# A change to a kernel

A Trainium2 kernel in raw Bass. Each change is traced through the code before it is run; then its result is given, and at the end why.

## The inputs

From the reference program:

~~~python
kernel_name = 'mk_sandwich_d1_jaxref_r4_185ccd'
_drawn_inputs = setup_inputs
def setup_inputs(seed: int=0):
    np.random.seed(seed)
    _w = jnp.asarray
    def _L0_attn_setup():
        import jax, jax.numpy as jnp
        import numpy as np
        EMBED = 1024
        HEADS = 16
        HEAD_DIM = EMBED // HEADS
        ROT = 64
        B, S = (1, 512)
        MASK_VAL = -1000000000.0
        def _rotate_every_two(x):
            r = jnp.stack((x[..., 1::2], x[..., ::2]), axis=-1)
            return r.reshape(x.shape)
        def _fixed_pos_embedding(seq_len, rot_dim):
            inv_freq = 1.0 / 10000.0 ** (jnp.arange(0, rot_dim, 2, dtype=jnp.float32) / rot_dim)
            t = jnp.arange(seq_len, dtype=jnp.float32)
            sinusoid = jnp.einsum('i,j->ij', t, inv_freq)
            return (jnp.sin(sinusoid), jnp.cos(sinusoid))
        def _apply_rotary(x, sin, cos):
            sin = jnp.repeat(sin[None, :, None, :], 2, axis=3)
            cos = jnp.repeat(cos[None, :, None, :], 2, axis=3)
            return x * cos + _rotate_every_two(x) * sin
        key = jax.random.key(seed)
        ks = jax.random.split(key, 5)
        sc = 0.02
        return {'hidden_states': jax.random.normal(ks[0], (B, S, EMBED), jnp.float32), 'Wq': jax.random.normal(ks[1], (EMBED, EMBED), jnp.float32) * sc, 'Wk': jax.random.normal(ks[2], (EMBED, EMBED), jnp.float32) * sc, 'Wv': jax.random.normal(ks[3], (EMBED, EMBED), jnp.float32) * sc, 'Wo': jax.random.normal(ks[4], (EMBED, EMBED), jnp.float32) * sc}
    _L0_attn_in = _L0_attn_setup()
    def _L0_ffn_setup():
        import jax, jax.numpy as jnp
        import numpy as np
        ALPHA = 32
        R = 16
        SCALING = ALPHA / R
        key = jax.random.key(seed)
        k1, k2, k3, k4 = jax.random.split(key, 4)
        B_, S, D = (4, 512, 1024)
        H, r, O = (8, R, 1024)
        x = jax.random.normal(k1, (B_, S, D), dtype=jnp.float32)
        A = jax.random.normal(k2, (H, r, D), dtype=jnp.float32) * 0.02
        Bm = jax.random.normal(k3, (H, O, r), dtype=jnp.float32) * 0.02
        Wr = jax.random.normal(k4, (H, D), dtype=jnp.float32) * 0.02
        br = jnp.zeros((H,), dtype=jnp.float32)
        return {'x': x, 'A': A, 'B': Bm, 'Wr': Wr, 'br': br}
    _L0_ffn_in = _L0_ffn_setup()
    _d = {'L0_attn_hidden_states': _L0_attn_in['hidden_states'], 'L0_attn_Wq': _L0_attn_in['Wq'], 'L0_attn_Wk': _L0_attn_in['Wk'], 'L0_attn_Wv': _L0_attn_in['Wv'], 'L0_attn_Wo': _L0_attn_in['Wo'], 'L0_ffn_A': _L0_ffn_in['A'], 'L0_ffn_B': _L0_ffn_in['B'], 'L0_ffn_Wr': _L0_ffn_in['Wr'], 'L0_ffn_br': _L0_ffn_in['br']}
    _x0 = _d['L0_attn_hidden_states']
    _d['L0_attn_hidden_states'] = jax.random.normal(jax.random.fold_in(jax.random.key(seed), 1), (4, 512, 1024), dtype=_x0.dtype)
    del _x0
    return _d
def setup_inputs(seed=0):
    import zlib
    import numpy as np
    out = dict(_drawn_inputs(seed))
    spreads = {'L0_ffn_br': (0.0, 0.1)}
    factors = {}
    for name, (base, spread) in spreads.items():
        noise = np.random.default_rng([zlib.crc32(name.encode()), seed]).standard_normal(out[name].shape)
        drawn = base * np.exp(spread * noise) if base else spread * noise
        out[name] = jnp.asarray(drawn.astype(out[name].dtype))
    for name, factor in factors.items():
        out[name] = (out[name] * factor).astype(out[name].dtype)
    return out
~~~

## The kernel

This version passes the check below. Parts that the changes do not touch are left out, as marked.

~~~python
from contextlib import ExitStack
import concourse.bass as bass
from concourse import mybir
F32 = mybir.dt.float32
F32R = mybir.dt.float32r
ALU = mybir.AluOpType
ACT = mybir.ActivationFunctionType
AX = mybir.AxisListType
P = 128
EMBED = 1024
SEQ = 512
BATCHES = 4
HEADS = 16
DH = EMBED // HEADS
TOKENS = BATCHES * SEQ
KC = EMBED // P
PAIRS = HEADS // 2
QT = SEQ // P
STEPS = 2 * QT
HALVES = 2
# ... lines 21 to 27 stand in the diff
HR = EXPERTS * RANK
# ... lines 29 to 42 left out
WO_AT = {STEPS * WO_EARLY + 4: 0} | {WO_SLOT + s: c for s, c in ((4, 1), (9, 2), (10, 3), (12, 4), (13, 5), (16, 6), (17, 7))}
WO_POOL_AT = {STEPS * WO_EARLY + 6: 0} | {WO_SLOT + s: c for s, c in ((6, 1), (9, 2), (10, 3), (13, 4), (16, 5), (17, 6), (18, 7))}
# ... lines 45 to 51 stand in the diff
        def sb(stack, name, shape, dt=F32):
            return stack.enter_context(nc.sbuf_tensor(name, shape, dt))
        def sem(name):
            return ctx.enter_context(nc.semaphore(name))
        bank = [ctx.enter_context(nc.psum_tensor(f"bank{i}", [P, 512], F32)) for i in range(8)]
        grp_ps = bank[0:2]
        sc_ps = bank[2:4]
        pt_ps = bank[4:6]
        o_ps = bank[6]
        tr_ps = bank[7]
# ... lines 62 to 65 left out
        sL.close()
        big_hi = sb(ctx, "big_hi", [P, 8192], F32R)
# ... lines 68 to 76 stand in the diff
        sA = ExitStack()
        xin = sb(sA, "xin", [P, 2, EMBED])
# ... lines 79 to 86 left out
        ident = sb(ctx, "ident", [P, P])
# ... lines 88 to 104 left out
        sB = ExitStack()
# ... lines 106 to 108 left out
        w_sum = sb(sB, "w_sum", [P, EMBED])
        rope = sb(sB, "rope", [P, SEQ])
# ... lines 111 to 125 stand in the diff
        hold_lo = xn[:, 1, :].rearrange("p (c t) -> p c t", c=KC)
# ... lines 127 to 135 stand in the diff
        br_sb = sb(sC, "br_sb", [P, ARW])
# ... lines 137 to 157 left out
        x1_shifted = sb(sC, "x1_shifted", [P, EMBED])
# ... lines 159 to 165 stand in the diff
        ln_stat = sem("ln_stat")
# ... lines 167 to 170 left out
        tr_done = sem("tr_done")
        tr_hi = sem("tr_hi")
        tr_lo = sem("tr_lo")
        v_hi_done = sem("v_hi_done")
# ... lines 175 to 184 stand in the diff
        qk_hi_done = sem("qk_hi_done")
# ... lines 186 to 195 left out
        pv_done = sem("pv_done")
        olow_done = sem("olow_done")
        osum_done = sem("osum_done")
# ... lines 199 to 247 left out
        def late(count, first):
            return not isinstance(count, int) or count >= first
        def real(u):
            return not isinstance(u, int) or 0 <= u < UNITS
        def trailing(u, s, lag):
            at = s - lag
            a, q = u - 1 + at // STEPS, at % STEPS
            return a, q, STEPS * a + q
        def x_fill(batch, c):
            return CHUNKS * batch + c
        def x_count(u, half, ahead):
# ... lines 259 to 266 stand in the diff
            return u == 1 if isinstance(u, int) and u < 2 else ahead and not (isinstance(u, int) and u == 2 * AHEAD + 1)
        def ahead_tile(u):
            return u + EARLY - 2
        def x_buffer(n):
            if not isinstance(n, int) or n >= EARLY:
                return xin[:, 0, :], x_in[0], 16 * (n - EARLY // 2 - 1)
            if n % 4 in (2, 3):
# ... lines 274 to 280 stand in the diff
                slot(0, 1, half)
# ... lines 282 to 317 left out
        def _(sp):
# ... lines 319 to 325 left out
            def hold_x(n, kept_before):
                sp.wait_ge(tr_lo, kept_before + 2)
                for kept, staged in zip(xT_hold, (hold_hi, hold_lo)):
# ... lines 329 to 346 stand in the diff
                    batch = 2 * half + b
                    sp.dma_start(scratch[2 * pair + h, :, batch * SEQ:(batch + 1) * SEQ],
                                 o_sum[:, h, :]).then_inc(o_out[h], 16)
            def load_wo(c):
                if c == 0:
# ... lines 352 to 360 stand in the diff
                    sp.wait_ge(oT_lo_done, t - 1)
# ... lines 362 to 371 left out
            load_w(0, 0, 0)
# ... lines 373 to 381 stand in the diff
                u = 2 * pair + b + UPH * half
                crossing = isinstance(pair, int) and pair == 0
                stored = (PAIRS - 1, half - 1) if crossing else (pair - 1, half)
# ... lines 385 to 390 stand in the diff
                    load_x(ahead_tile(u) + 1)
# ... lines 392 to 397 left out
                if isinstance(u, int) and u == UNITS - 2:
                    for h in range(2):
                        sp.wait_ge(w_sum_done[h], 2 * PAIRS)
                        sp.wait_ge(o_out[h], 16 * UPH)
                    load_oT(0, 0)
                    load_oT(1, 1)
# ... lines 404 to 411 stand in the diff
                        load_wo(c)
# ... lines 413 to 415 left out
                if isinstance(u, int) and u == UNITS + 1:
                    sp.wait_ge(s_done, STEPS * UNITS)
                    sp.wait_ge(neg_done, STEPS * UNITS)
                    sp.dma_start(ar_raw[:, :, :], ar).then_inc(ffn_in, 16)
# ... lines 420 to 427 stand in the diff
            run_slots(sp, slot)
            sp.wait_ge(pv_done, HEADS * BATCHES)
            for h in range(2):
                sp.wait_ge(o_out[h], 16 * UNITS)
            def turn(t, i):
                more = tiled(t + 2) and not (isinstance(t, int) and t >= TILES - 2)
# ... lines 434 to 458 left out
        def _(pool):
# ... lines 460 to 476 left out
            def w_pairs(m, n):
                pool.wait_ge(w_in[m], 16 * n + 16)
                if m == 1:
                    pool.wait_ge(w_lo_done[0], n + 1)
                elif late(n, 1):
                    pool.wait_ge(w_lo_done[1], n)
                even, odd = w_raw[:, m, 0:EMBED:2], w_raw[:, m, 1:EMBED:2]
                pool.tensor_tensor(w_sum[:, 0:EMBED:2], even, odd, ALU.add)
# ... lines 485 to 508 stand in the diff
                    if isinstance(u, int) and u == UNITS and s in (4, 5):
# ... lines 510 to 512 left out
                    if isinstance(u, int) and u == UNITS + 1 and s == 3:
                        pool.wait_ge(bt_hi_done, 1)
                        pool.tensor_tensor(bt_lo, bt_raw, bt_hi.bitcast(F32), ALU.subtract).then_inc(bt_lo_done, 1)
# ... lines 516 to 557 left out
        def _(act):
# ... lines 559 to 565 left out
            def x_normal(n):
                act.wait_ge(ln_dve, LN_STEPS * (n + 1))
                if isinstance(n, int) and 2 <= n < EARLY:
                    act.wait_ge(tr_done, x_fill((n - 2) // 4, 2 * ((n - 2) % 4) + 1) + 1)
                normal(xn[:, n % 2 if isinstance(n, int) and n < EARLY else 0, :], x_buffer(n)[0]).then_inc(normed, 1)
            def x_chunk(batch, c):
                act.wait_ge(tr_done, x_fill(batch, c) + 1)
# ... lines 573 to 591 stand in the diff
                    n = P * (q % QT + 1)
# ... lines 593 to 596 left out
            def pt_high(u, s):
                a, q, g = trailing(u, s, 3)
                if real(a):
# ... lines 600 to 603 left out
                    act.activation(pT_hi[:, h, 0:i + 1, P * i:P * i + P],
                                   pt_ps[q % 2][:, 0:P * (i + 1)].rearrange("p (j t) -> p j t", j=i + 1),
                                   ACT.Copy).then_inc(pt_hi_done, 1)
            def q_high(u, b):
                act.wait_ge(rot_done, 2 * u + 1)
                if late(u, 2):
                    act.wait_ge(s_done, STEPS * (u - 1))
                for h in range(2):
                    own = slice(DH * h, DH * h + DH)
                    act.activation(q_hl[own, b, h, :], rot[own, :], ACT.Copy).then_inc(qk_hi_done, 1)
            def k_high(u, b, h):
                own, other = slice(DH * h, DH * h + DH), slice(DH * (1 - h), DH * (1 - h) + DH)
# ... lines 616 to 636 stand in the diff
                ln_start(6)
# ... lines 638 to 644 left out
                k_high(0, 0, 1)
# ... lines 646 to 661 stand in the diff
                    if s == 1 and real(u - 2):
                        o_lower(u - 2, 0)
# ... lines 664 to 678 stand in the diff
                    if b == 1 and s == 4 and not (isinstance(u, int) and u >= UNITS - 1):
# ... lines 680 to 689 stand in the diff
                    if isinstance(u, int) and u == UNITS + 1:
# ... lines 691 to 694 left out
                        if s == 3:
                            act.wait_ge(ffn_in, 32)
                            act.activation(ar_hi, ar_raw[:, :, :], ACT.Copy).then_inc(ffn_hi_done, 1)
                            o_lower(u - 2, 1)
                        if s == 4:
# ... lines 700 to 706 stand in the diff
                act.activation(wo_hi[c], wo_raw[c], ACT.Copy).then_inc(wo_hi_done, 1)
            def oT_high(t, i, count):
                act.wait_ge(oT_in[i], count)
                if late(t, 2):
                    act.wait_ge(y_done, t - 1)
                act.activation(oT_hi[:, i, :, :], oT[:, i, :, :], ACT.Copy).then_inc(oT_hi_done, 1)
# ... lines 713 to 729 left out
            for c in range(4, CHUNKS):
# ... lines 731 to 739 stand in the diff
                act.wait_ge(x2t_done, 2 * t + k + 1)
                if late(t, 1) and k == 0:
                    act.wait_ge(low_done, t)
                act.activation(x2T_hi[:, 4 * k:4 * k + 4, :], x2_bank(t, k)[:, :].rearrange("p (c t) -> p c t", c=4),
                               ACT.Copy).then_inc(x2T_hi_done, 1)
            def shift(dst):
                return act.activation(dst, dst, ACT.Identity, bias=nmr_last[:, 0:1], scale=1.0)
            def mixture(t, i):
# ... lines 748 to 757 left out
                else:
                    first = normal(res[:, i, half(0)], e_bank(t, 0)[:, :])
# ... lines 760 to 816 left out
        def _(dve):
# ... lines 818 to 850 left out
            def x_chunk(batch, c):
                dve.wait_ge(tr_hi, x_fill(batch, c) + 1)
                at = (slice(None), batch % 2, slice(4 * (c % 2), 4 * (c % 2) + 4),
# ... lines 854 to 856 left out
            def hold_chunk(u, c, half, ahead):
# ... lines 858 to 860 left out
                at = (slice(None), slice(PART * c, PART * c + PART), slice(None))
# ... lines 862 to 887 left out
            def pt_low(u, s):
                a, q, g = trailing(u, s, 3)
                if real(a):
                    i, h = q % QT, q // QT
                    dve.wait_ge(pt_hi_done, g + 1)
                    at = (slice(None), h, slice(0, i + 1), slice(P * i, P * i + P))
                    dve.tensor_tensor(pT_lo[at], pt_ps[q % 2][:, 0:P * (i + 1)].rearrange("p (j t) -> p j t", j=i + 1),
# ... lines 895 to 905 stand in the diff
                dve.tensor_tensor(q_hl[other, b, h, :], rot[own, :], q_hl[own, b, h, :].bitcast(F32),
                                  ALU.subtract).then_inc(qk_lo_done, 1)
            def k_low(u, b, h):
                own = slice(DH * h, DH * h + DH)
# ... lines 910 to 926 stand in the diff
                rotate(0, 0, 0)
# ... lines 928 to 938 left out
            def slot(pair, b, half, ahead=False):
# ... lines 940 to 944 left out
                for s in range(STEPS):
# ... lines 946 to 951 stand in the diff
                        if s in (4, 5):
# ... lines 953 to 957 left out
                        pt_low(u, s)
# ... lines 959 to 966 stand in the diff
# ... lines 967 to 1049 left out
            x_half(6, 0)
# ... lines 1051 to 1057 stand in the diff
                dve.wait_ge((e0_done, e_done)[k], t + 1)
                half_stats(k, e_bank(t, k)[:, :])
            def e_scale(t, i):
# ... lines 1061 to 1065 left out
                dve.tensor_tensor(nmr[:, :], nm3[:, :], nm1[:, i:i + 1], ALU.add).then_inc(shifted, 1)
# ... lines 1067 to 1178 left out
            dve.scalar_tensor_tensor(out=res[:, 1, half(1)], in0=e_bank(last, 1)[:, :], scalar=rstd_last[:, 0:1],
                                     in1=x1_shifted[:, half(1)], op0=ALU.mult, op1=ALU.add).then_inc(last_sum, 1)
            dve.wait_ge(last_res, 1)
            dve.tensor_tensor(res[:, 1, half(0)], res[:, 1, half(0)], x1_shifted[:, half(0)], ALU.add).then_inc(last_add, 1)
        @block.tensor
        def _(pe):
            def products(dst, terms, first, last):
                for n, (lhsT, rhs) in enumerate(terms):
                    mm = pe.matmul(dst, lhsT, rhs, start=first and n == 0, stop=last and n == len(terms) - 1)
                return mm
# ... lines 1189 to 1195 stand in the diff
                for k in range(4):
                    col = P * (4 * (c % 2) + k)
                    last = pe.transpose(x_bank(batch, c)[:, P * k:P * k + P], xn[:, c // 2 % 2, col:col + P], ident[:, :])
                last.then_inc(tr_done, 1)
            def warm(count):
                for _ in range(count):
                    pe.matmul(grp_ps[1][:, :], q_hl[:, 0, 0, 0:P], q_hl[:, 0, 0, :], start=True, stop=True)
# ... lines 1203 to 1210 stand in the diff
                for k in range(PART):
# ... lines 1212 to 1253 stand in the diff
                    ab = (b + 1 + (s - 1) // STEPS) % 2
# ... lines 1255 to 1279 left out
            def attend(a, b, h):
                if real(a):
                    g = STEPS * a + QT * h + QT - 1
# ... lines 1283 to 1299 stand in the diff
                    if isinstance(t, int) and t == 0:
                        pe.wait_ge(rot_done, 2 * UNITS)
                    pe.wait_ge(oT_hi_done, t + 1)
                    pe.wait_ge(oT_lo_done, t + 1)
                    if isinstance(t, int) and t == 1:
# ... lines 1305 to 1312 stand in the diff
                    if isinstance(t, int) and t == 0 and k == 0:
                        pe.wait_ge(wo_hi_done, c + 1)
                        pe.wait_ge(wo_lo_done, c + 1)
                    cols = slice(512 * k, 512 * k + 512)
# ... lines 1317 to 1322 left out
                    last.then_inc(y0_done, 1)
# ... lines 1324 to 1341 stand in the diff
                        attend(u - 2, b, 1)
# ... lines 1343 to 1356 left out
            for n, count in enumerate((6, 7, 4, 0)):
# ... lines 1358 to 1370 stand in the diff
                elif not (final(t) and k == 1):
                    pe.wait_ge(x2T_hi_done, 2 * t + k)
                    pe.wait_ge(x2T_lo_done, 2 * t + k)
                src = x1_of(t, i)
# ... lines 1375 to 1398 left out
            def experts_half(t, k):
# ... lines 1400 to 1408 left out
                cols = slice(512 * k, 512 * k + 512)
# ... lines 1410 to 1482 left out
    wqkv = np.ascontiguousarray(np.stack([pair_blocks(w) for w in (L0_attn_Wq, L0_attn_Wk, L0_attn_Wv)]))
# ... lines 1484 to 1507 left out
~~~

## The check

Each version is built for the chip and then run in the instruction-level simulator with its race detector on. The run must end, and the outputs must be finite and agree with the reference within bounds. A version can fail by a data race, a semaphore race, a deadlock, NaN or inf, wrong values, a read of memory that it has not written, or a refusal by the build. The simulator fills memory that was never written with NaN and refuses most reads of bytes that still belong to an earlier tile.

## Change 1, to the kernel above

~~~diff
--- before.py
+++ after.py
@@ -21,7 +21,6 @@
 UNITS = PAIRS * BATCHES
 UPH = UNITS // HALVES
 GROUP_MM = 3 * KC
-MM_STEP = 3 * GROUP_MM // STEPS
 TILES = TOKENS // P
 EXPERTS = 8
 RANK = 16
@@ -45,7 +44,8 @@
 EARLY = TILES // 2
 AHEAD = EARLY // 2
 PART = KC // 2
-HOLD_AT = (4, 7)
+HOLD_AT = (1, 3)
+QUAD = 4
 X_BANKS = (4, 5, 6, 7, 2, 3)
 def sandwich_kernel(nc, x, wqkv, wo, ar, bt, br, cos, sin, scratch, out):
     with ExitStack() as ctx:
@@ -68,9 +68,14 @@
         big_lo = sb(ctx, "big_lo", [P, 8192], F32R)
         xT_hi = big_hi[:, :].rearrange("p (b c t) -> p b c t", b=2, c=KC)
         xT_lo = big_lo[:, :].rearrange("p (b c t) -> p b c t", b=2, c=KC)
-        w_raw = sb(ctx, "w_raw", [P, 3, EMBED])
-        w_hi = sb(ctx, "w_hi", [P, 3, EMBED], F32R)
-        w_lo = sb(ctx, "w_lo", [P, 3, EMBED], F32R)
+        w_raw = sb(ctx, "w_raw", [P, 2, EMBED])
+        w_hi = sb(ctx, "w_hi", [P, 2, EMBED], F32R)
+        w_lo = sb(ctx, "w_lo", [P, 2, EMBED], F32R)
+        wv_hi = sb(ctx, "wv_hi", [P, 2, EMBED], F32R)
+        sV = ExitStack()
+        wv_raw = sb(sV, "wv_raw", [P, 2, EMBED])
+        sV.close()
+        wv_lo = sb(ctx, "wv_lo", [P, 2, EMBED], F32R)
         oT_hi = w_hi[:, 0:2, :].rearrange("p i (c t) -> p i c t", c=KC)
         oT_lo = w_lo[:, 0:2, :].rearrange("p i (c t) -> p i c t", c=KC)
         xT_hold = [nc.dram_tensor(f"xT_hold_{n}", (P, KC, 2 * SEQ), F32, kind="Internal").ap() for n in ("hi", "lo")]
@@ -111,15 +116,17 @@
         rot = sb(sB, "rot", [P, SEQ])
         mask = sb(sB, "mask", [P, SEQ])
         v_hl = sb(sB, "v_hl", [P, 2, QT, 2, 2 * DH], F32R)
-        raw = sb(sB, "raw", [P, SEQ])
         sign = sb(sB, "sign", [P, 1])
         prob = sb(sB, "prob", [P, 4, SEQ])
-        pT_hi = sb(sB, "pT_hi", [P, 2, QT, SEQ], F32R)
-        pT_lo = sb(sB, "pT_lo", [P, 2, QT, SEQ], F32R)
+        sH = ExitStack()
+        holes = sb(sH, "holes", [P, 4, QT, SEQ])
+        sH.close()
+        pT = sb(sB, "pT", [P, 4, QT, SEQ], F32R)
+        pT_hi, pT_lo = pT[:, 0:2, :, :], pT[:, 2:4, :, :]
         nmax = sb(sB, "nmax", [P, 4])
         rsum = sb(sB, "rsum", [P, 4])
         rinv = sb(sB, "rinv", [P, 4])
-        o_low = sb(sB, "o_low", [DH, SEQ])
+        o_low = holes[0:DH, :, 1, 0:P]
         o_sum = sb(sB, "o_sum", [DH, 2, SEQ])
         low_masked = sb(sB, "low_masked", [P, P])
         hold_hi = xin[:, 1, :].rearrange("p (c t) -> p c t", c=KC)
@@ -127,9 +134,9 @@
         sB.close()
         sC = ExitStack()
         xres = land[:, EMBED * (KC - 2):EMBED * KC].rearrange("p (i n) -> p i n", i=2)
-        bt_raw = w_raw[:, 2, :]
-        bt_hi = w_hi[:, 2, :]
-        bt_lo = w_lo[:, 2, :]
+        bt_raw = wv_raw[:, 1, :]
+        bt_hi = wv_hi[:, 0, :]
+        bt_lo = wv_lo[:, 0, :]
         x1 = sb(sC, "x1", [P, 2, EMBED])
         x1_last = sb(sC, "x1_last", [P, EMBED])
         ar_raw = sb(sC, "ar_raw", [P, KC, ARW])
@@ -159,7 +166,11 @@
         sC.close()
         tables_in = sem("tables_in")
         x_in = [sem(f"x_in{i}") for i in range(4)]
-        w_in = [sem(f"w_in{m}") for m in range(3)]
+        w_in = [sem(f"w_in{m}") for m in range(2)]
+        wv_in = [sem(f"wv_in{p}") for p in range(2)]
+        wv_hi_done = sem("wv_hi_done")
+        wv_lo_done = sem("wv_lo_done")
+        v_sum_done = sem("v_sum_done")
         consts = sem("consts")
         eps_set = sem("eps_set")
         k_zeroed = sem("k_zeroed")
@@ -175,10 +186,9 @@
         v_lo_done = sem("v_lo_done")
         held = sem("held")
         xT_in = [sem(f"xT_in{i}") for i in range(4)]
-        w_hi_done = [sem(f"w_hi_done{m}") for m in range(3)]
-        w_lo_done = [sem(f"w_lo_done{m}") for m in range(3)]
+        w_hi_done = [sem(f"w_hi_done{m}") for m in range(2)]
+        w_lo_done = [sem(f"w_lo_done{m}") for m in range(2)]
         grp_done = sem("grp_done")
-        v_read = sem("v_read")
         w_sum_done = [sem(f"w_sum_done{m}") for m in range(2)]
         rope_set = sem("rope_set")
         rot_done = sem("rot_done")
@@ -259,8 +269,31 @@
             if ahead:
                 return 2 * CHUNKS + 2 * (u - 2)
             return 2 * CHUNKS if half == 0 and isinstance(u, int) and u < 2 else 4 * CHUNKS
-        def v_fill(u, half, ahead):
-            return u - 1 + x_count(u, half, ahead)
+        def v_job(m):
+            return m // QUAD, m % QUAD // 2, 2 * (m % 2)
+        def v_bank(m):
+            return o_ps if m == 0 else tr_ps
+        def v_summed_in(u):
+            return [0, 1] if u == 0 else [u + 1] if u < UNITS - 1 else []
+        def v_read_in(u):
+            return [0, 1] if u == 1 else [u] if 2 <= u < UNITS else []
+        def v_pair(m, p, lo):
+            g, b, j = v_job(m)
+            d = slice(DH * lo, DH * lo + DH)
+            if p == 0:
+                return v_hl[:, b, j:j + 2, :, d]
+            if b == 0 and j == 0 and g % 2:
+                return pT[:, :, 3, 2 * P:3 * P].rearrange("p (t h) d -> p t h d", t=2)[:, :, :, d]
+            return pT[:, j:j + 2, 3 if b else 2, 0:2 * P].rearrange("p t (h d) -> p t h d", h=2)[:, :, :, d]
+        def v_sums(m, p):
+            return v_bank(m)[:, :].rearrange("p (t q h d) -> p t q h d", t=2, q=2, h=2)[:, :, p, :, :]
+        def v_tile(a, j, h):
+            g, p, b = a // QUAD, a % QUAD // 2, a % 2
+            if p == 0:
+                return v_hl[:, b, j, h, :]
+            if b == 0 and j < 2 and g % 2:
+                return pT[:, 2 * j + h, 3, 2 * P:3 * P]
+            return pT[:, j, 3 if b else 2, P * h:P * h + P]
         def x_chunks(u, s):
             return ([], [0, 1], [], [2, 3], [4, 5], [6, 7], [], [])[s] if isinstance(u, int) and u == 0 else []
         def prepares(u, ahead):
@@ -274,7 +307,7 @@
                 return prob[:, 2 * (n % 4) - 4:2 * (n % 4) - 2, :].rearrange("p a b -> p (a b)"), x_in[n % 4], 16 * (n // 4) + 16
             return xin[:, n % 4, :], x_in[n % 4], 16 * (n // 4) + 16
         def x_bank(batch, c):
-            return bank[X_BANKS[x_fill(batch, c) % len(X_BANKS)]]
+            return bank[X_BANKS[c % len(X_BANKS)] if batch == 0 else 2 + c % 4]
         def run_slots(eng, slot):
             for half in range(HALVES):
                 slot(0, 0, half)
@@ -329,18 +362,20 @@
                     sp.dma_start(kept[:, :, bass.ds((n - EARLY) * P, P)], staged).then_inc(held, 16)
             def load_xT(b):
                 sp.wait_ge(held, 32 * EARLY + 32)
-                sp.wait_ge(grp_done, 3 * (UPH - 2 + b) + 3)
+                sp.wait_ge(grp_done, 2 * (UPH - 2 + b) + 2)
+                sp.wait_ge(v_sum_done, UPH - 2 + 2 * b)
                 for i in range(2):
                     for kept, xT in zip(xT_hold, (xT_hi, xT_lo)):
                         sp.dma_start(xT[:, b, PART * i:PART * i + PART, :].bitcast(F32), kept[:, PART * i:PART * i + PART, SEQ * b:SEQ * b + SEQ]
                                      ).then_inc(xT_in[2 * b + i], 16)
             def load_w(m, n, pair):
-                if late(n, 1) and m < 2:
+                if late(n, 1):
                     sp.wait_ge(w_sum_done[m], n)
-                elif late(n, 1):
-                    sp.wait_ge(w_hi_done[m], n)
-                    sp.wait_ge(w_lo_done[m], n)
                 sp.dma_start(w_raw[:, m, :], wqkv[m, pair, :, :]).then_inc(w_in[m], 16)
+            def load_wv(g, p):
+                if g > 0:
+                    sp.wait_ge(v_sum_done, QUAD * g)
+                sp.dma_start(wv_raw[:, p, :], wqkv[2, (2 * g + p) % PAIRS, :, :]).then_inc(wv_in[p], 16)
             def store_o(u, pair, b, half, h):
                 if real(u):
                     sp.wait_ge(osum_done, 2 * u + h + 1)
@@ -352,9 +387,11 @@
                     sp.wait_ge(held, 32 * EARLY + 32)
                     sp.wait_ge(normed, TILES)
                 elif c == 2:
-                    sp.wait_ge(grp_done, 3 * (UNITS - 1))
+                    sp.wait_ge(grp_done, 2 * (UNITS - 1))
+                    sp.wait_ge(v_sum_done, UNITS - 2)
                 elif c == 6:
-                    sp.wait_ge(grp_done, 3 * UNITS)
+                    sp.wait_ge(grp_done, 2 * UNITS)
+                    sp.wait_ge(v_sum_done, UNITS)
                 sp.dma_start(wo_raw[c], wo[c * P:(c + 1) * P, :]).then_inc(wo_in[c], 16)
             def load_oT(t, i):
                 if late(t, 2):
@@ -373,9 +410,10 @@
             load_x(2)
             load_x(3)
             sp.dma_start(rope[:, :], cos).then_inc(tables_in, 16)
-            sp.dma_start(raw[:, :], sin).then_inc(tables_in, 16)
+            sp.dma_start(rot[:, :], sin).then_inc(tables_in, 16)
             load_w(1, 0, 0)
-            load_w(2, 0, 0)
+            load_wv(0, 0)
+            load_wv(0, 1)
             for n in range(4, EARLY):
                 load_x(n)
             def slot(pair, b, half, ahead=False):
@@ -385,6 +423,9 @@
                 more = b == 0 and not (isinstance(u, int) and u >= UNITS - 2)
                 n = pair + PAIRS * half + 1
                 nxt = (pair + 1) % PAIRS if isinstance(pair, int) else pair + 1
+                if u % QUAD == QUAD - 1 and u < UNITS - 1:
+                    load_wv(u // QUAD + 1, 0)
+                    load_wv(u // QUAD + 1, 1)
                 if isinstance(u, int) and u in (UPH - 1, UPH):
                     load_xT(u - UPH + 1)
                 if prepares(u, ahead):
@@ -404,8 +445,7 @@
                 if isinstance(u, int) and u == UNITS - 1:
                     for c in range(2, 6):
                         load_wo(c)
-                    sp.wait_ge(w_hi_done[2], 2 * PAIRS)
-                    sp.wait_ge(w_lo_done[2], 2 * PAIRS)
+                    sp.wait_ge(v_sum_done, UNITS)
                     sp.dma_start(bt_raw, bt).then_inc(bt_in, 16)
                 if isinstance(u, int) and u == UNITS:
                     for c in range(6, KC):
@@ -420,8 +460,6 @@
                     sp.dma_start(br_sb[:, HR:ARW], br).then_inc(ffn_in, 16)
                     load_oT(3, 1)
                 store_o(u - 2, stored[0], b, stored[1], 0)
-                if more:
-                    load_w(2, n, nxt)
                 store_o(u - 2, stored[0], b, stored[1], 1)
                 if ahead:
                     hold_x(ahead_tile(u), x_count(u, half, ahead))
@@ -485,24 +523,28 @@
                 pool.tensor_tensor(w_sum[:, 1:EMBED:2], even, odd, ALU.subtract).then_inc(w_sum_done[m], 1)
             def w_low(m, n):
                 pool.wait_ge(w_hi_done[m], n + 1)
-                src = w_sum[:, :] if m < 2 else w_raw[:, m, :]
-                pool.tensor_tensor(w_lo[:, m, :], src, w_hi[:, m, :].bitcast(F32), ALU.subtract
+                pool.tensor_tensor(w_lo[:, m, :], w_sum[:, :], w_hi[:, m, :].bitcast(F32), ALU.subtract
                                    ).then_inc(w_lo_done[m], 1)
+            def wv_low(g, p):
+                pool.wait_ge(wv_hi_done, 2 * g + p + 1)
+                pool.tensor_tensor(wv_lo[:, p, :], wv_raw[:, p, :], wv_hi[:, p, :].bitcast(F32), ALU.subtract
+                                   ).then_inc(wv_lo_done, 1)
             for m in range(2):
                 w_pairs(m, 0)
                 w_low(m, 0)
-            w_low(2, 0)
+            wv_low(0, 0)
+            wv_low(0, 1)
             def slot(pair, b, half, ahead=False):
                 u = 2 * pair + b + UPH * half
                 n = pair + PAIRS * half
                 for s in range(STEPS):
                     divide(u, s)
-                    if s == 1 and b == 0 and real(u) and late(n, 1):
-                        w_low(2, n)
+                    if u % QUAD == QUAD - 1 and u < UNITS - 1 and s in (3, 4):
+                        wv_low(u // QUAD + 1, s - 3)
                     if b == 1 and not (isinstance(u, int) and u >= UNITS - 1):
-                        if s in (2, 5):
-                            w_pairs(s // 5, n + 1)
-                        if s in (4, 7):
+                        if s in (1, 6):
+                            w_pairs(s // 6, n + 1)
+                        if s in (5, 7):
                             w_low(s // 7, n + 1)
                     if isinstance(u, int) and STEPS * u + s == STEPS * UNITS - 5:
                         oT_low(0, 0)
@@ -573,19 +615,19 @@
                 dst = xT_hi[:, batch % 2, 4 * (c % 2):4 * (c % 2) + 4, P * (c // 2):P * (c // 2) + P]
                 act.activation(dst, x_bank(batch, c)[:, :].rearrange("p (c t) -> p c t", c=4), ACT.Copy).then_inc(tr_hi, 1)
             def hold_chunk(u, c, fill):
-                act.wait_ge(tr_done, fill + c + 2)
+                act.wait_ge(tr_done, fill + c + 1)
                 if c == 0:
                     act.wait_ge(held, 32 * (u - 1))
                 act.activation(hold_hi[:, PART * c:PART * c + PART, :].bitcast(F32R),
                                tr_ps[:, :].rearrange("p (c t) -> p c t", c=PART), ACT.Copy).then_inc(tr_hi, 1)
             def w_high(m, n):
-                if m < 2:
-                    act.wait_ge(w_sum_done[m], n + 1)
-                else:
-                    act.wait_ge(w_in[m], 16 * n + 16)
+                act.wait_ge(w_sum_done[m], n + 1)
                 if late(n, 1):
-                    act.wait_ge(grp_done, 6 * n - 2 + m)
-                act.activation(w_hi[:, m, :], w_sum[:, :] if m < 2 else w_raw[:, m, :], ACT.Copy).then_inc(w_hi_done[m], 1)
+                    act.wait_ge(grp_done, 4 * n - 1 + m)
+                act.activation(w_hi[:, m, :], w_sum[:, :], ACT.Copy).then_inc(w_hi_done[m], 1)
+            def wv_high(g, p):
+                act.wait_ge(wv_in[p], 16 * g + 16)
+                act.activation(wv_hi[:, p, :], wv_raw[:, p, :], ACT.Copy).then_inc(wv_hi_done, 1)
             def exponent(u, s):
                 a, q, g = trailing(u, s, 1)
                 if real(a):
@@ -616,21 +658,17 @@
                 act.wait_ge(rot_done, 2 * u + 2)
                 act.activation(k_hh[other, b, h, :], rot[own, :], ACT.Copy)
                 act.activation(k_hh[own, b, h, :], rot[own, :], ACT.Copy).then_inc(qk_hi_done, 1)
-            def v_raw(u, b):
-                act.wait_ge(grp_done, 3 * u + 3)
-                act.activation(raw[:, :], grp_ps[b][:, :], ACT.Copy).then_inc(v_read, 1)
-            def v_high(u, b, fill):
-                act.wait_ge(tr_done, fill + 1)
-                if late(u, 2):
-                    act.wait_ge(pv_done, 2 * (u - 1))
-                act.activation(v_hl[:, b, :, :, 0:DH].rearrange("p j h d -> p (j h) d"),
-                               tr_ps[:, :].rearrange("p (j d) -> p j d", d=DH), ACT.Copy).then_inc(v_hi_done, 1)
+            def v_high(m, p):
+                act.wait_ge(v_sum_done, m + 1)
+                if m > 2:
+                    act.wait_ge(pv_done, 2 * (m - 2))
+                act.activation(v_pair(m, p, 0), v_sums(m, p), ACT.Copy).then_inc(v_hi_done, 1)
             def o_lower(a, h):
                 n = 2 * a + h
                 act.wait_ge(pv_done, n + 1)
                 if late(n, 1):
                     act.wait_ge(osum_done, n)
-                act.activation(o_low[:, :], o_ps[DH:2 * DH, :], ACT.Copy).then_inc(olow_done, 1)
+                act.activation(o_low, o_ps[DH:2 * DH, :].rearrange("p (a n) -> p a n", a=4), ACT.Copy).then_inc(olow_done, 1)
             def first_slot():
                 x_chunk(1, 0)
                 x_chunk(1, 1)
@@ -646,16 +684,16 @@
             def slot(pair, b, half, ahead=False):
                 u = 2 * pair + b + UPH * half
                 n = pair + PAIRS * half
-                fill = v_fill(u, half, ahead)
+                fill = x_count(u, half, ahead)
                 if isinstance(u, int) and u == 0:
                     first_slot()
                     return
                 for s in range(STEPS):
+                    if s == 0:
+                        for m in v_read_in(u):
+                            v_high(m, 0)
+                            v_high(m, 1)
                     exponent(u, s)
-                    if s == 0 and real(u - 1):
-                        v_raw(u - 1, 1 - b)
-                    if s == 2 and real(u - 1):
-                        v_high(u - 1, 1 - b, fill)
                     if prepares(u, ahead) and s == 6:
                         ln_start(ahead_tile(u) + 1)
                     pt_high(u, s)
@@ -664,15 +702,15 @@
                     if s == 5 and real(u - 2) and not (isinstance(u, int) and u > UNITS):
                         o_lower(u - 2, 1)
                     if real(u):
-                        if s == 0 and b == 0 and late(n, 1):
-                            w_high(2, n)
+                        if u % QUAD == QUAD - 1 and u < UNITS - 1 and s in (2, 3):
+                            wv_high(u // QUAD + 1, s - 2)
                         if s == 3:
                             q_high(u, b)
                         if s == 6:
                             k_high(u, b, 0)
                             k_high(u, b, 1)
                         if b == 1 and not (isinstance(u, int) and u == UNITS - 1):
-                            if s == 6:
+                            if s == 7:
                                 w_high(1, n + 1)
                     if ahead and s in HOLD_AT:
                         hold_chunk(u, HOLD_AT.index(s), fill)
@@ -680,10 +718,10 @@
                         w_high(0, n + 1)
                     if prepares(u, ahead) and s == 7:
                         if ahead:
-                            act.wait_ge(tr_done, fill + 3)
+                            act.wait_ge(tr_done, fill + 2)
                         x_normal(ahead_tile(u) + 1)
                     if isinstance(u, int) and u == UNITS - 1 and s in (3, 6):
-                        act.wait_ge(grp_done, 3 * u + s // 3)
+                        act.wait_ge(grp_done, 2 * u + s // 3)
                         oT_high(s // 6, s // 6, 16)
                     if isinstance(u, int) and STEPS * u + s in WO_AT:
                         wo_high(WO_AT[STEPS * u + s])
@@ -700,7 +738,7 @@
                             ln_start(ln_second(0))
                     if isinstance(u, int) and u == UNITS and s == 5:
                         act.wait_ge(bt_in, 16)
-                        act.wait_ge(grp_done, 3 * UNITS)
+                        act.wait_ge(v_sum_done, UNITS)
                         act.activation(bt_hi, bt_raw, ACT.Copy).then_inc(bt_hi_done, 1)
             def wo_high(c):
                 act.wait_ge(wo_in[c], 16)
@@ -731,9 +769,10 @@
                 x_chunk(0, c)
             w_high(1, 0)
             ln_start(4)
-            w_high(2, 0)
+            wv_high(0, 0)
             x_normal(4)
             ln_start(5)
+            wv_high(0, 1)
             x_normal(5)
             run_slots(act, slot)
             def x2T_high(t, k):
@@ -895,11 +934,11 @@
                                       pT_hi[at].bitcast(F32), ALU.subtract).then_inc(pt_lo_done, 1)
             def rotate(u, b, k):
                 m = 2 * u + k
-                dve.wait_ge(grp_done, 3 * u + k + 1)
+                dve.wait_ge(grp_done, 2 * u + k + 1)
                 if late(m, 1):
                     dve.wait_ge(qk_hi_done, 4 * u + 2 * k)
                     dve.wait_ge(qk_lo_done, 4 * u + 2 * k)
-                dve.tensor_tensor(rot[:, :], grp_ps[(b + k) % 2][:, :], rope[:, :], ALU.mult).then_inc(rot_done, 1)
+                dve.tensor_tensor(rot[:, :], grp_ps[k][:, :], rope[:, :], ALU.mult).then_inc(rot_done, 1)
             def q_low(u, b, h):
                 own, other = slice(DH * h, DH * h + DH), slice(DH * (1 - h), DH * (1 - h) + DH)
                 dve.wait_ge(qk_hi_done, 4 * u + 1 + h)
@@ -910,17 +949,16 @@
                 dve.wait_ge(qk_hi_done, 4 * u + 3 + h)
                 dve.tensor_tensor(k_lo[own, b, h, :], rot[own, :], k_hh[own, b, h, :].bitcast(F32), ALU.subtract
                                   ).then_inc(qk_lo_done, 1)
-            def v_low(u, b):
-                dve.wait_ge(v_hi_done, u + 1)
-                dve.tensor_tensor(v_hl[:, b, :, :, DH:2 * DH].rearrange("p j h d -> p (j h) d"),
-                                  tr_ps[:, :].rearrange("p (j d) -> p j d", d=DH),
-                                  v_hl[:, b, :, :, 0:DH].rearrange("p j h d -> p (j h) d").bitcast(F32),
-                                  ALU.subtract).then_inc(v_lo_done, 1)
+            def v_low(m, p):
+                dve.wait_ge(v_hi_done, 2 * m + p + 1)
+                dve.tensor_tensor(v_pair(m, p, 1), v_sums(m, p), v_pair(m, p, 0).bitcast(F32), ALU.subtract
+                                  ).then_inc(v_lo_done, 1)
             def o_add(a, h):
                 dve.wait_ge(olow_done, 2 * a + h + 1)
                 if late(a, 1):
                     dve.wait_ge(o_out[h], 16 * a)
-                dve.tensor_tensor(o_sum[:, h, :], o_ps[0:DH, :], o_low[:, :], ALU.add).then_inc(osum_done, 1)
+                dve.tensor_tensor(o_sum[:, h, :].rearrange("p (a n) -> p a n", a=4),
+                                  o_ps[0:DH, :].rearrange("p (a n) -> p a n", a=4), o_low, ALU.add).then_inc(osum_done, 1)
             def first_slot():
                 x_half(6, 1)
                 ln_variance(6)
@@ -946,6 +984,10 @@
                     negate(u, s)
                     if not closing or (u == UNITS and s == 0):
                         pt_low(u, s - 1)
+                    if s == 0:
+                        for m in v_read_in(u):
+                            v_low(m, 0)
+                            v_low(m, 1)
                     if s == 0 and real(u - 1):
                         k_low(u - 1, 1 - b, 1)
                     if real(u):
@@ -959,8 +1001,6 @@
                     if real(u):
                         if s in (3, 6):
                             rotate(u, b, s // 6)
-                    if s == 2 and real(u - 1):
-                        v_low(u - 1, 1 - b)
                     if s == 1 and real(u - 2):
                         o_add(u - 2, 0)
                     if s == 6 and real(u - 2) and not (closing and u > UNITS):
@@ -1051,7 +1091,7 @@
             x_scale(5)
             dve.wait_ge(tables_in, 32)
             dve.wait_ge(rope_set, 2)
-            dve.scalar_tensor_tensor(out=rope[:, :], in0=raw[:, :], scalar=sign[:, 0:1], in1=rope[:, :],
+            dve.scalar_tensor_tensor(out=rope[:, :], in0=rot[:, :], scalar=sign[:, 0:1], in1=rope[:, :],
                                      op0=ALU.mult, op1=ALU.add).then_inc(rope_set, 1)
             run_slots(dve, slot)
             def e_stats(t, k):
@@ -1189,7 +1229,7 @@
             def x_chunk(batch, c):
                 f = x_fill(batch, c)
                 pe.wait_ge(normed, 4 * batch + c // 2 + 1)
-                reads = f + 1 - len(X_BANKS)
+                reads = f + 1 - (len(X_BANKS) if batch == 0 else 4)
                 if reads > 0:
                     pe.wait_ge(tr_hi, reads)
                     pe.wait_ge(tr_lo, reads)
@@ -1203,8 +1243,8 @@
             def hold_chunk(u, c, half, ahead):
                 pe.wait_ge(normed, ahead_tile(u) + 1)
                 if c == 0:
-                    pe.wait_ge(v_hi_done, u)
-                    pe.wait_ge(v_lo_done, u)
+                    pe.wait_ge(v_hi_done, 2 * u + 2)
+                    pe.wait_ge(v_lo_done, 2 * u + 2)
                 else:
                     pe.wait_ge(tr_hi, x_count(u, half, ahead) + 1)
                     pe.wait_ge(tr_lo, x_count(u, half, ahead) + 1)
@@ -1212,42 +1252,54 @@
                     col = P * (PART * c + k)
                     last = pe.transpose(tr_ps[:, P * k:P * k + P], xn[:, 0, col:col + P], ident[:, :])
                 last.then_inc(tr_done, 1)
-            def v_turn(u, turned):
-                pe.wait_ge(v_read, u + 1)
-                pe.wait_ge(tr_hi, turned)
-                pe.wait_ge(tr_lo, turned)
-                if late(u, 1):
-                    pe.wait_ge(v_hi_done, u)
-                    pe.wait_ge(v_lo_done, u)
-                for k in range(QT):
-                    last = pe.transpose(tr_ps[:, P * k:P * k + P], raw[:, P * k:P * k + P], ident[:, :])
-                last.then_inc(tr_done, 1)
-            def project(u, b, n, half, first, count, early=False):
+            def project(u, b, n, first, count, early=False):
                 for mm in range(first, first + count):
                     k, at = mm // GROUP_MM, mm % GROUP_MM
                     c, part = at // 3, at % 3
                     if at == 0:
                         pe.wait_ge(w_hi_done[k], n + 1)
                         pe.wait_ge(w_lo_done[k], n + 1)
-                        if k == 1 and late(u, 1):
-                            pe.wait_ge(v_read, u)
-                        elif k == 2 or late(u, 1):
-                            pe.wait_ge(rot_done, 2 * u + k // 2)
-                        if isinstance(u, int) and u == 0 and k == 0 and early:
+                        if u > 0:
+                            pe.wait_ge(rot_done, 2 * u - 1 + k)
+                        if u == 0 and k == 0 and early:
                             pe.wait_ge(tr_hi, PART)
                             pe.wait_ge(tr_lo, PART)
-                        elif isinstance(u, int) and u in (0, 1) and k == 0:
+                        elif u in (0, 1) and k == 0:
                             pe.wait_ge(tr_hi, x_fill(b, CHUNKS - 1) + 1)
                             pe.wait_ge(tr_lo, x_fill(b, CHUNKS - 1) + 1)
-                    if isinstance(u, int) and u in (UPH, UPH + 1) and k == 0 and part == 0 and c % PART == 0:
+                    if u == UPH + 1 and k == 0 and part == 0 and c % PART == 0:
                         pe.wait_ge(xT_in[2 * b + c // PART], 32)
                     w = (w_lo if part == 2 else w_hi)[:, k, P * c:P * c + P]
                     xt = (xT_lo if part == 1 else xT_hi)[:, b, c, :]
-                    halved = isinstance(u, int) and u == 0 and k == 0
+                    halved = u == 0 and k == 0
                     cols = slice(0 if not halved or early else SEQ // 2, SEQ // 2 if early else SEQ)
-                    done = pe.matmul(grp_ps[(b + k) % 2][:, cols], w, xt[:, cols], start=at == 0, stop=at == GROUP_MM - 1)
+                    done = pe.matmul(grp_ps[k][:, cols], w, xt[:, cols], start=at == 0, stop=at == GROUP_MM - 1)
                     if at == GROUP_MM - 1 and not early:
                         done.then_inc(grp_done, 1)
+            def v_project(m, kept, first, count):
+                g, b, j0 = v_job(m)
+                for mm in range(2 * first, 2 * (first + count)):
+                    t, at = mm // GROUP_MM, mm % GROUP_MM
+                    c, part = (at // 2, at % 2) if at < 2 * KC else (at - 2 * KC, 2)
+                    if mm == 0:
+                        pe.wait_ge(wv_hi_done, 2 * g + 2)
+                        if m > 1:
+                            pe.wait_ge(v_hi_done, 2 * m)
+                            pe.wait_ge(v_lo_done, 2 * m)
+                        if kept:
+                            pe.wait_ge(tr_hi, kept)
+                            pe.wait_ge(tr_lo, kept)
+                    if mm == 2 * KC:
+                        pe.wait_ge(wv_lo_done, 2 * g + 2)
+                    if m == UPH and t == 0 and part == 0 and c % PART == 0:
+                        pe.wait_ge(xT_in[c // PART], 32)
+                    tile = slice(P * (j0 + t), P * (j0 + t) + P)
+                    x_t = (xT_lo if part == 1 else xT_hi)[:, b, c, tile]
+                    w = (wv_lo if part == 2 else wv_hi)[:, :, P * c:P * c + P]
+                    done = pe.matmul(v_bank(m)[:, 2 * P * t:2 * P * t + 2 * P].rearrange("p (a n) -> p a n", a=2), x_t, w,
+                                     start=at == 0, stop=at == GROUP_MM - 1)
+                if first + count == GROUP_MM:
+                    done.then_inc(v_sum_done, 1)
             def scores(u, s, b):
                 a, q, g = trailing(u, s, 1)
                 if real(a):
@@ -1283,17 +1335,18 @@
                     pe.wait_ge(pt_hi_done, g + 1)
                     pe.wait_ge(pt_lo_done, g + 1)
                     if h == 0:
-                        pe.wait_ge(v_hi_done, a + 1)
-                        pe.wait_ge(v_lo_done, a + 1)
+                        m = QUAD * (a // QUAD) + 2 * (a % 2) + 1
+                        pe.wait_ge(v_hi_done, 2 * m + 1 + a % QUAD // 2)
+                        pe.wait_ge(v_lo_done, 2 * m + 1 + a % QUAD // 2)
                     if late(2 * a + h, 1):
                         pe.wait_ge(osum_done, 2 * a + h)
                     for j in (0, 1, 3, 2):
                         cols = slice(P * j, SEQ)
                         if j != 2:
-                            pe.matmul(o_ps[:, cols], v_hl[:, b, j, h, :], pT_hi[:, h, j, cols], start=j == 0, stop=False)
-                        pe.matmul(o_ps[0:DH, cols], v_hl[:, b, j, h, 0:DH], pT_lo[:, h, j, cols], start=False, stop=False)
+                            pe.matmul(o_ps[:, cols], v_tile(a, j, h), pT_hi[:, h, j, cols], start=j == 0, stop=False)
+                        pe.matmul(o_ps[0:DH, cols], v_tile(a, j, h)[:, 0:DH], pT_lo[:, h, j, cols], start=False, stop=False)
                         if j == 2:
-                            last = pe.matmul(o_ps[:, cols], v_hl[:, b, j, h, :], pT_hi[:, h, j, cols], start=False, stop=True)
+                            last = pe.matmul(o_ps[:, cols], v_tile(a, j, h), pT_hi[:, h, j, cols], start=False, stop=True)
                     last.then_inc(pv_done, 1)
             def y_half(t, i, k, c0, c1):
                 if k == 0 and c0 == 0 and c1 > c0:
@@ -1305,8 +1358,6 @@
                         pe.wait_ge(neg_done, STEPS * UNITS - 1)
                     if late(t, 2):
                         pe.wait_ge(x1_done, t - 1)
-                if isinstance(t, int) and t == 0 and k == 1 and c0 == 0:
-                    pe.wait_ge(v_read, UNITS)
                 if isinstance(t, int) and t == 1 and k == 1 and c0 == 0:
                     pe.wait_ge(neg_done, STEPS * UNITS)
                 for c in range(c0, c1):
@@ -1324,18 +1375,23 @@
             def slot(pair, b, half, ahead=False):
                 u = 2 * pair + b + UPH * half
                 n = pair + PAIRS * half
+                total = GROUP_MM * (2 + len(v_summed_in(u)))
+                third = 4 if u == 0 else 3
+                kept = x_count(u, half, ahead) + 2 if ahead else 0
+                def project_next(first, count):
+                    if real(u):
+                        for at in range(first, min(first + count, total)):
+                            if at < 2 * GROUP_MM:
+                                project(u, b, n, at, 1)
+                            else:
+                                v_project(v_summed_in(u)[at // GROUP_MM - 2], kept, at % GROUP_MM, 1)
                 for s in range(STEPS):
-                    third = MM_STEP // 3
-                    def project_third(k):
-                        if real(u):
-                            project(u, b, n, half, MM_STEP * s + third * k, third)
-                    project_third(0)
-                    if s == 2 and real(u - 1):
-                        v_turn(u - 1, x_count(u, half, ahead))
+                    per = 8 if u == UNITS - 1 else 3 * third
+                    project_next(per * s, third)
                     scores(u, s, b)
-                    project_third(1)
+                    project_next(per * s + third, third)
                     turn_probs(u, s)
-                    project_third(2)
+                    project_next(per * s + 2 * third, per - 2 * third)
                     if s == 0:
                         attend(u - 2, b, 0)
                     if s == (3 if isinstance(u, int) and u == UNITS + 1 else 4):
@@ -1358,13 +1414,13 @@
                 x_chunk(0, 2 * n)
                 x_chunk(0, 2 * n + 1)
                 warm(count)
-            project(0, 0, 0, 0, 0, GROUP_MM, True)
+            project(0, 0, 0, 0, GROUP_MM, True)
             run_slots(pe, slot)
             def x2_turn(t, i, k):
                 pe.wait_ge((x1_half, x1_done)[k], t + 1)
                 if isinstance(t, int) and t == 0 and k == 0:
-                    pe.wait_ge(v_hi_done, UNITS)
-                    pe.wait_ge(v_lo_done, UNITS)
+                    pe.wait_ge(v_hi_done, 2 * UNITS)
+                    pe.wait_ge(v_lo_done, 2 * UNITS)
                 elif isinstance(t, int) and t == 0:
                     pe.wait_ge(pt_hi_done, STEPS * UNITS)
                     pe.wait_ge(pt_lo_done, STEPS * UNITS)
~~~

### Trace

1. The diff in order, without judgement.
- Constants: `MM_STEP` goes; `HOLD_AT` becomes (1, 3); `QUAD = 4`.
- `w_raw`, `w_hi`, `w_lo` shrink to two blocks. `wv_hi` and `wv_lo` are new, and `wv_raw` sits on `wv_lo`'s bytes.
- `raw` and `o_low` lose their space. `pT_hi` and `pT_lo` become views of `pT`; `holes` lies under `pT`; `bt_*` move to `wv_*`.
- Semaphores: `wv_in`, `wv_hi_done`, `wv_lo_done`, `v_sum_done` in; `v_read` out. `grp_done` counts 2 per unit, `v_hi_done`/`v_lo_done` 2 per job.
- Helpers `v_job`, `v_bank`, `v_pair`, `v_sums`, `v_tile`; `x_bank` for batch 1 uses banks 2 to 5.
- SP: `load_xT`, `load_wv`, `load_wo` and `bt` waits. Pool: `wv_low`, new steps for `w_pairs`/`w_low`. ACT: `wv_high`, `v_high`, `o_lower`, hold counts. DVE: `rotate` bank, `v_low`, `o_add`, sin in `rot`. PE: `project`, `v_project`, `attend`, slot schedule, removed `v_turn`.

2. Job arithmetic. UNITS = 32, UPH = 16. Job m covers quad m//4, batch parity m%4//2, token tiles j0 and j0+1, two pairs: 2·2·128 = 512 columns, one bank. `v_summed_in`: slot 0 sums 0 and 1, slot u sums u+1, slot 30 sums 31. `v_read_in`: slot 1 reads 0 and 1, slot u reads u. Both cover 0..31, so `v_hi_done` ends at 64, the value `x2_turn` awaits.

3. Product counts. GROUP_MM = 24. Slot 0: total 96, 12 per step, 8 steps = 96. Slots 1..30: total 72, 9·8 = 72. Slot 31: total 48 at 8 per step, ended after s=5. In `v_project` each position does two matmuls, 48 in all: t = mm//24, parts 0/1 for at<16, part 2 for 16..23. These are x_hi·w_hi, x_lo·w_hi and x_hi·w_lo. Output is tokens by (pair, head, d), which is what `v_sums` unpacks. The start for t=1 clears bits over the bank, not data, as the Trainium skill's PSUM page states, and t=0 is already finished. The values close.

4. Do the V tiles in `pT` hit live probabilities? `pt_high` writes key tile 0..i at columns 128i, so row j uses only columns from 128j. V uses row 2 columns 0:256, row 3 columns 0:256, and row 3 columns 256:384. `o_low` uses row 1 columns 0:128. All are holes and disjoint. `v_tile` indexes agree with `v_pair`: block j with P*h, or 2j+h in the alternate case.

5. Are V tiles overwritten before attention reads them? `v_high` waits `pv_done` ≥ 2(m-2), units through m-3. Quad g+1: m=4g+4 overwrites `v_hl` b=0 (reader 4g), cleared through 4g+1. Its pair-1 part would meet reader 4g+2, not yet cleared, but for that job the place alternates with g's parity. m=4g+5 clears 4g+2, the reader of its tiles; m=4g+6 clears 4g+3. m=31 waits 58, enough. Jobs 0..2 have no earlier reader. Closed by `act.wait_ge(pv_done, 2 * (m - 2))` with the `g % 2` case.

6. Does attention wait for enough? a=0: m=1, count 3. a=1: m=3, count 7. a=2: m=1, count 4. a=3: m=3, count 8. Could a=1 hang? `attend(1)` runs in PE slot 3 s=0 and needs job 3, read in ACT slot 3 s=0 before `exponent`. That needs `v_sum_done` 4 (PE slot 2) and `pv_done` 2 (PE slot 2). It proceeds.

7. `tr_ps` and `o_ps` reuse. Job 0 in `o_ps` is followed by `attend(0)`, which needs count 3, so both halves of job 0 are read. Job m>1 waits `v_hi_done`, `v_lo_done` ≥ 2m. In ahead slots, hold chunk 0 waits 2u+2, chunk 1 waits `x_count`+1, and `v_project` waits `kept` = `x_count`+2. At u=2: `tr_done` 17 and 18, matching ACT's `fill + c + 1`. Hold steps 1 and 3 precede position 48, in s=5. The PE call site of `hold_chunk` is left out.

8. Setup transposes. Batch 0 uses banks 4,5,6,7,2,3,4,5; batch 1 uses 2,3,4,5 twice. f=8 needs f=4 read: reads = 5. f=11 needs f=7: reads = 8. Banks 6 and 7 are free by the wait of 8 in `project` for u=0.

9. Weights. SP slot 3 waits `v_sum_done` 4, met in PE slot 2; ACT writes `wv_hi` at s=2,3; Pool writes `wv_lo` at s=3,4; PE starts the job in s=5. `wv_low` reads and writes the same bytes element for element. `bt_raw` is block 1 and `bt_lo` block 0, so they do not overlap; both wait `v_sum_done` 32. For Q/K, `grp_done` 4n-1+m equals 2(2n-1)+m+1, the last reader.

10. xT reload. SP slot 15 waits `grp_done` 30 and `v_sum_done` 14, after jobs 12 and 13, the last for b=0. Job 16 in PE slot 15 waits `xT_in[0]`, `xT_in[1]` ≥ 32. Slot 16 waits 32 and 16; unit 17 waits `xT_in[2..3]`. `load_wv(4)` precedes `load_xT(0)` on SP, and needs only PE slot 14. `load_wo` c=2 waits 62 and 30 (jobs 28, 29 done). No cycle.

11. `grp_ps`: k=0 waits `rot_done` 2u-1, k=1 waits 2u, each the previous read of that bank. The removed `v_read` wait in `y_half` is covered by `rot_done` 64 at k=0.

12. Is one bank read by two engines at once? `v_high(m, 0)` increments, ACT goes on with `v_high(m, 1)`, and DVE's `v_low(m, 0)` waits only 2m+1. Both then read the same bank, different columns, with nothing between them. The skill's PSUM page says read with read on one bank × quadrant collides on silicon. They are both reads with no data hazard. Whether the detector counts such a pair is not settled by any printed line, so this stays the main risk.

13. sin in `rot`: the rope instruction waits `tables_in` 32, and the later `rotate` is on the same engine and also reads `rope`. It has no wait of its own on the rope result; the body of `ln_variance`, called between the two, is left out. Space: shared +4 KiB, sB -4 KiB, so the attention phase is level; sC sits 4 KiB higher and its total cannot be formed.

14. `o_lower` and `o_add` reshape 512 columns as 4×128 on both sides, legal for ACT and DVE with one PSUM input.

15. Weighing. Counts, lifetimes and slot order close. The riskiest new access is V inside `pT`, closed by the `pv_done` wait and the parity case. The open points are the two-engine read of step 12 and the sC space. No certain fault was found, so a pass is forecast, with a bank conflict as the main alternative.

Verdict before the run: it passes the check (chance of passing: 66 in 100).

### Result

The version failed with a data race.

~~~text
PsumBankConflict: PSUM bank conflict (core 0): DVE READ(bank6) and the earlier Activation READ(bank6) both use PSUM bank 6, partitions 0-31, and nothing orders them: the earlier instruction is Activation instruction #53 and engine DVE is only synchronized with Activation instructions through #52.
Prior Instruction I-1658 : ACT Activation wait:S[v_sum_done]>=1 out=[dt.float32r@pT_set+1024:[[8192, 128], [2048, 2], [128, 2], [1, 64]]] in=[dt.float32@bank6_set+128:[[512, 128], [256, 2], [1, 128]], 0, 1, 0] func=ActivationFunctionType.Copy  update:S[v_hi_done]++1
Current Instruction I-4449 : DVE TensorTensor wait:S[v_hi_done]>=1 out=[dt.float32r@v_hl_set+64:[[2048, 128], [128, 4], [1, 64]]] in=[dt.float32@bank6_set:[[512, 128], [256, 2], [1, 128]], dt.float32@v_hl_set:[[2048, 128], [128, 4], [1, 64]]] op=AluOpType.subtract  update:S[v_lo_done]++1
~~~

## Trying a fix

Step 12 found this: Activation's `v_high(0, 1)` (input offset 128) and DVE's `v_low(0, 0)`, waiting only `v_hi_done` >= 1, both read bank6. Both lower halves must wait for the job's second upper read, count `2 * m + 2`.

~~~diff
--- before.py
+++ after.py
@@ -951,5 +951,5 @@
                                   ).then_inc(qk_lo_done, 1)
             def v_low(m, p):
-                dve.wait_ge(v_hi_done, 2 * m + p + 1)
+                dve.wait_ge(v_hi_done, 2 * m + 2)
                 dve.tensor_tensor(v_pair(m, p, 1), v_sums(m, p), v_pair(m, p, 0).bitcast(F32), ALU.subtract
                                   ).then_inc(v_lo_done, 1)
~~~

`v_high` raises `v_hi_done` to 2m+2 without waiting for either `v_low` of that job, so no cycle forms. Jobs 0 and 1 use different banks, and job m+1 overwrites `tr_ps` only after `v_lo_done` 2m+2. No space or count changes. The remaining risk is a fault the first one hid: the left-out wait before sin is read from `rot`, or the hold chunks' call site. Chance of passing: 80 in 100.

The patched version passed the check.

The run confirms that no unordered pair in bank 6 or `tr_ps` remains for the detector, and it bears out the space and hold-chunk order left open. It shows nothing of a chip, where the patched version was not run.

The patch cures the fault and gives up only the overlap of `v_low(m, 0)` with `v_high(m, 1)`. The forecast's "left-out wait before sin is read from `rot`" is false: `dve.wait_ge(tables_in, 32)` is printed.

## Why change 1 failed

The rule comes from the Trainium skill's PSUM page: two engines may not be in one bank × quadrant at once, reads against reads included, whatever the columns. Before the change one activation did all of ACT's reading of a unit's V bank, so `dve.wait_ge(v_hi_done, u + 1)` covered all of it.

A chip would be harmed where the two reads overlap in time, which nothing prevents: the same page reports `PSUM_COLLISION`, status 1004, and mostly wrong data for such reads. This kernel on a chip: not run.

The trace in hindsight. Step 12 found the exact pair and the rule, then set it aside: "Whether the detector counts such a pair is not settled by any printed line". It took the lack of a data hazard as room for a pass. The check as printed does not name a PSUM bank conflict, but the PSUM page counts two reads by different engines as a collision, and the result reports the conflict as a data race. The wait 2m+1 with ACT's second read next in its queue was enough to make this conflict the forecast. Step 15's "No certain fault was found" repeats the error.

Step 7 checked `tr_ps` and `o_ps` only for reuse by PE, not for ACT beside DVE within one job.

Steps 3 and 5 hold on a recount, and the patched version passed with their counts and lifetimes unchanged.

To carry over. When one engine's read of a PSUM bank is split into two instructions with a semaphore increment each, check each part against every access by another engine to the same bank and quadrant. Each such pair needs an order, in either direction, even when columns are disjoint and both only read. Here the order comes from making DVE's first read wait for both parts.
